# A change to a kernel

A Trainium2 kernel in Tile. Each change is traced through the code before it is run; then its result is given, and at the end why.

## The inputs

From the reference program:

~~~python
kernel_name = 'mk_conv_preact_d4_conv_nchw128_4a3cc7'
~~~

The reference program's inputs, by name, type and shape:

~~~text
x: float32 [8, 128, 64, 64]
L0_conv_conv_w: float32 [64, 64, 3, 3]
L0_conv_conv_b: float32 [64]
L0_conv_expand_w: float32 [64, 128]
L0_conv_concat_w: float32 [128, 64]
L0_conv_concat_b: float32 [64]
L0_conv_ln_g: float32 [64]
L0_conv_ln_b: float32 [64]
L0_conv_in_w: float32 [64, 256]
L0_conv_in_b: float32 [256]
L0_conv_conv1d_w: float32 [3, 128]
L0_conv_conv1d_b: float32 [128]
L0_conv_xproj_w: float32 [128, 36]
L0_conv_dt_w: float32 [4, 128]
L0_conv_dt_b: float32 [128]
L0_conv_A_log: float32 [128, 16]
L0_conv_D_ssm: float32 [128]
L0_conv_out_w: float32 [128, 64]
L0_conv_out_b: float32 [64]
L1_conv_w_down: float32 [128, 128, 9]
L1_conv_w_up: float32 [128, 128, 9]
L1_conv_w_right: float32 [128, 128, 9]
L1_conv_w_left: float32 [128, 128, 9]
L2_conv_w1: float32 [128, 128, 5, 1]
L2_conv_w3: float32 [128, 1, 3, 1]
L2_conv_w4: float32 [128, 3, 1, 8]
L3_conv_offset_w: float32 [27, 128, 3, 3]
L3_conv_offset_b: float32 [27]
L3_conv_dcn_w: float32 [128, 128, 3, 3]
L3_conv_dcn_b: float32 [128]
L3_conv_gamma: float32 [128]
L3_conv_beta: float32 [128]
~~~

## The kernel

This version passes the check below. Parts that the changes do not touch are left out, as marked.

~~~python
from contextlib import ExitStack
import numpy as np
import concourse.bass as bass
import concourse.tile as tile
from concourse import mybir
from concourse._compat import with_exitstack
from concourse.masks import make_identity
F32 = mybir.dt.float32
I32 = mybir.dt.int32
AF = mybir.ActivationFunctionType
ALU = mybir.AluOpType
PSUM = bass.MemoryType.PSUM
DRAM = bass.MemoryType.DRAM
P = 128
B, C, H, W = 8, 128, 64, 64
HW = H * W
NB2 = B // 2
GC, D, DI, N, R, KC = 64, 64, 128, 16, 4, 3
T = 512
TR = T // W
NCH = HW // T
KK = 9
SIDE = H + 3
SX = W + 4
NT = HW // P
@with_exitstack
def conv_preact_kernel(ctx: ExitStack, tc: tile.TileContext, a: dict, out: bass.AP):
# ... lines 28 to 30 left out
    const = ctx.enter_context(tc.tile_pool(name="const", bufs=1))
    dram = ctx.enter_context(tc.tile_pool(name="dram", bufs=1, space=DRAM))
    ident = const.tile([P, P], F32, name="ident")
    make_identity(nc, ident)
    gmat = const.tile([P, P], F32, name="gmat")
    nc.gpsimd.memset(gmat, 0.25)
    gview = gmat.rearrange("p (g q) -> p g q", q=4)
    nc.gpsimd.affine_select(
        out=gview, in_=gview, pattern=[[-4, 32], [0, 4]], compare_op=ALU.is_ge,
        fill=0.0, base=0, channel_multiplier=1,
    )
    nc.gpsimd.affine_select(
        out=gview, in_=gview, pattern=[[4, 32], [0, 4]], compare_op=ALU.is_ge,
        fill=0.0, base=3, channel_multiplier=-1,
    )
    eps = const.tile([P, 1], F32, name="eps")
    nc.gpsimd.memset(eps, 1e-5)
    x1d = [dram.tile([C, HW], F32, name=f"x1d{b}") for b in range(B)]
    x2d = [dram.tile([C, HW], F32, name=f"x2d{b}") for b in range(B)]
    od = [dram.tile([C, HW], F32, name=f"od{b}") for b in range(B)]
    x3d = [dram.tile([C, HW], F32, name=f"x3d{b}") for b in range(B)]
# ... lines 52 to 90 stand in the diff
def layer0(tc, a, ident, gmat, x_in, x1d, norm1):
    nc = tc.nc
    CH = 2 * T
    CR = CH // W
    NCK = HW // CH
    with ExitStack() as ctx:
        wp = ctx.enter_context(tc.tile_pool(name="l0w", bufs=1))
        w2 = ctx.enter_context(tc.tile_pool(name="l0", bufs=2))
        pu = ctx.enter_context(tc.tile_pool(name="l0u", bufs=2, space=PSUM))
        pdt = ctx.enter_context(tc.tile_pool(name="l0dt", bufs=1, space=PSUM))
        py = ctx.enter_context(tc.tile_pool(name="l0y", bufs=1, space=PSUM))
        pg = ctx.enter_context(tc.tile_pool(name="l0g", bufs=1, space=PSUM))
        def load(name, shape, *parts):
            t = wp.tile(shape, F32, name=name)
# ... lines 105 to 112 left out
        xproj_w = load("xproj_w", [DI, R + 2 * N], (ALL, a["xproj_w"]))
# ... lines 114 to 124 left out
        a_neg = load("a_neg", [DI, N], (ALL, a["A_log"]))
# ... lines 126 to 129 left out
        with tc.manual_schedule():
            nc.scalar.preload_act_table_set("exp_and_others")
            nc.vector.tensor_add(out_b, out_b, concat_b)
            eps = wp.tile([P, 1], F32, name="eps0")
            nc.gpsimd.memset(eps, 1e-5)
            def ps_g(name):
                return pg.tile([P, T], F32, tag="g", name=name)
            avg = wp.tile([P, P], F32, name="avg")
# ... lines 138 to 142 left out
            ec = wp.tile([D, D], F32, name="ec")
            nc.vector.tensor_copy(ec, ps[LO, 0:D])
            row = wp.tile([D, 1], F32, name="row")
            nc.vector.reduce_sum(row, ec, axis=mybir.AxisListType.X)
            nc.vector.tensor_scalar_mul(row, row, -1.0 / D)
            ecc = wp.tile([D, D], F32, name="ecc")
# ... lines 149 to 151 left out
            cbc = wp.tile([P, 1], F32, name="cbc")
# ... lines 153 to 160 left out
            w_k = wp.tile([P, KC, DI], F32, name="w_k")
# ... lines 162 to 164 left out
            b_xc = wp.tile([DI, KC], F32, name="b_xc")
# ... lines 166 to 168 left out
            nc.vector.tensor_scalar(b_xc, b_xc, in_b[:, 0:1], c1_b, ALU.mult, ALU.add)
            ps = ps_g("ps_dt")
            nc.tensor.matmul(ps[:, 0:DI], lhsT=xdt_t, rhs=dt_w, start=True, stop=True)
            w_dt = wp.tile([DI, DI], F32, name="w_dt")
            nc.vector.tensor_copy(w_dt, ps[:, 0:DI])
            w_bc = wp.tile([DI, 2, 8, N], F32, name="w_bc")
            for i in range(2):
                nc.vector.tensor_copy(
                    w_bc[:, i], xproj_w[:, R + i * N : R + (i + 1) * N].unsqueeze(1).to_broadcast([DI, 8, N])
# ... lines 178 to 180 left out
            quad = wp.tile([P, 32], F32, name="quad")
            nc.vector.tensor_copy(quad, ident[:, 0:32])
            for j in range(1, 4):
                nc.vector.tensor_add(quad, quad, ident[:, 32 * j : 32 * j + 32])
            m_u = wp.tile([P, 4, 8, N], F32, name="m_u")
            nc.vector.tensor_copy(
                m_u, quad.rearrange("p (r d) -> p r d", d=8).unsqueeze(3).to_broadcast([P, 4, 8, N])
            )
            m_dt = wp.tile([P, 4, 8, N], F32, name="m_dt")
            nc.vector.tensor_mul(
                m_dt, m_u, a_neg.unsqueeze(1).unsqueeze(1).to_broadcast([P, 4, 8, N])
            )
            m_y = wp.tile([P, 4, 32], F32, name="m_y")
# ... lines 194 to 202 left out
            def norm_product(mv, gm, name):
                ps = ps_g("ps_gn")
                nc.tensor.matmul(ps[:, 0:1], lhsT=gmat, rhs=mv[:, 0:1], start=True, stop=True)
# ... lines 206 to 208 left out
                nc.vector.scalar_tensor_tensor(
                    dm[:, 1:2], dm[:, 0:1], dm[:, 0:1], mv[:, 1:2], ALU.mult, ALU.add
                )
                ps = ps_g("ps_gv")
                nc.tensor.matmul(ps[:, 0:1], lhsT=gmat, rhs=dm[:, 1:2], start=True, stop=True)
                nc.vector.tensor_copy(dm[:, 2:3], ps[:, 0:1])
                return dm[:, 2:3]
            total = B * NCK
# ... lines 217 to 220 left out
            def logs(halves):
                for e, ln in halves:
                    nc.scalar.activation(ln, e, AF.Ln, bias=1.0)
                for v, _ in variances:
                    nc.scalar.activation(v, v, AF.Ln, bias=eps)
                nc.scalar.preload_act_table_set("exp_and_others")
                for v, rs in variances:
                    nc.scalar.activation(rs, v, AF.Exp, scale=-0.5)
                variances.clear()
            def at(when, what):
                events.setdefault(when, []).append(what)
            def plan_stats(b, t0):
                st = w2.tile([P, 8, 6], F32, name="st0")
                def part(i):
                    xs = w2.tile([P, T], F32, name="x_st")
                    nc.sync.dma_start(xs, x_in[b][:, i * T : (i + 1) * T])
                    at_next = lambda: nc.vector.bn_stats(st[:, i, :], xs)
                    return at_next
                def done():
                    mv = w2.tile([P, 2], F32, name="mv0")
                    nc.vector.bn_aggr(mv, st.rearrange("p a s -> p (a s)"))
                    gm = w2.tile([P, 1], F32, name="gm0")
                    rs = w2.tile([P, 1], F32, name="rs0")
                    variances.append((norm_product(mv, gm, "n0"), rs))
                    norm0[b] = gm, rs
                for i in range(8):
                    box = {}
                    at(t0 + 2 * i, lambda i=i, box=box: box.update(f=part(i)))
                    at(t0 + 2 * i + 3, lambda box=box: box["f"]())
                at(t0 + 20, done)
            def plan_chunk(c):
                b, g = c // NCK, c % NCK
                r0 = g * CR
                t0 = 16 * c
                s = S[c] = {}
                lo, hi = max(0, r0 - 1), min(H, r0 + CR + 1)
                first = lo - (r0 - 1)
                n_rows = hi - lo
                def load_x():
                    s["xr"] = w2.tile([P, CR + 2, W], F32, name="xr", bufs=4)
                    nc.sync.dma_start(
                        s["xr"][:, first : first + n_rows, :], x_in[b].rearrange("p (r w) -> p r w", w=W)[:, lo:hi, :]
                    )
                def normalize():
                    gm, rs = norm0[b]
                    s["xn"] = w2.tile([P, CR + 2, W], F32, name="xn", bufs=4)
                    sl = slice(first, first + n_rows)
                    nc.vector.tensor_scalar(s["xn"][:, sl, :], s["xr"][:, sl, :], gm, rs, ALU.subtract, ALU.mult)
                def half_x(h, rows=LO):
                    return s["xn"][rows, 1 + 8 * h : 9 + 8 * h, :].rearrange("p r w -> p (r w)")
                def t_product():
                    ps = ps_g("ps_t")
                    for h, sl in enumerate((LO, HI)):
# ... lines 274 to 276 left out
                    nc.scalar.activation(s["sq"], ps, AF.Square, bias=cbc)
                    nc.scalar.activation(s["tc"], ps, AF.Identity, bias=cbc)
                def t_var():
                    ps = ps_g("ps_var")
                    nc.tensor.matmul(ps, lhsT=avg, rhs=s["sq"], start=True, stop=True)
                    nc.scalar.copy(s["sq"], ps)
# ... lines 283 to 325 left out
                def v_exp():
                    nc.scalar.activation(s["e"], s["e"], AF.Exp, scale=-1.0)
# ... lines 328 to 330 left out
                def v_round():
                    s["w"] = w2.tile([DI, 2, T], F32, name="w", bufs=1)
                    nc.vector.tensor_scalar(s["w"], s["e"], 1.0, 1.0, ALU.add, ALU.subtract)
# ... lines 334 to 342 left out
                def bc_product(i, h):
# ... lines 344 to 349 left out
                    nc.scalar.copy(s["bc", h][:, i], ps)
                def y_gate(h):
                    y = s["y", h] = w2.tile([DI, T], F32, name="y", bufs=3)
                    nc.vector.scalar_tensor_tensor(y, s["xc"][:, h], d_ssm, s["ps_y", h], ALU.mult, ALU.add)
# ... lines 354 to 357 left out
                def conv_taps(ks):
# ... lines 359 to 361 left out
                    for k in ks:
                        dy, dx = k // 3 - 1, k % 3 - 1
                        for h, sl in enumerate((HI, LO)):
                            q0 = r0 + 8 * h
                            o0, o1 = max(0, -(q0 + dy)), min(TR, H - q0 - dy)
                            c0, c1 = max(0, -dx), min(W, W - dx)
                            nc.tensor.matmul(
                                s["ps_c"].rearrange("p (r w) -> p r w", w=W)[sl, o0:o1, c0:c1],
                                lhsT=conv[HI, k, :],
                                rhs=s["xn"][HI, 1 + 8 * h + o0 + dy : 1 + 8 * h + o1 + dy, c0 + dx : c1 + dx],
                                start=(k == 4), stop=(k == taps[-1]),
                            )
                    if taps[-1] in ks:
                        for h, sl in enumerate((HI, LO)):
                            nc.scalar.activation(
                                s["res"][HI, h], s["ps_c"][sl], AF.Relu, bias=conv_b[sl]
                            )
                def y_product():
                    ps = ps_g("ps_o")
                    for h, sl in enumerate((LO, HI)):
                        nc.tensor.matmul(ps[sl], lhsT=ec, rhs=half_x(h), start=True, stop=False)
                    for h, sl in enumerate((LO, HI)):
                        nc.tensor.matmul(ps[sl], lhsT=out_w, rhs=s["y", h], start=False, stop=True)
                    for h, sl in enumerate((LO, HI)):
                        nc.scalar.activation(s["res"][LO, h], ps[sl], AF.Relu, bias=out_b[sl])
                def out_add():
# ... lines 388 to 391 left out
                    nc.sync.dma_start(x1d[b][:, g * CH : (g + 1) * CH], res)
                def out_stats():
                    if g == 0:
                        s["st"] = w2.tile([P, 8, 6], F32, name="st1")
                    else:
                        s["st"] = S[c - 1]["st"]
                    for h in range(2):
                        nc.vector.bn_stats(s["st"][:, 2 * g + h, :], s["res"][:, h])
                def out_norm():
                    mv = w2.tile([P, 2], F32, name="mv1")
                    nc.vector.bn_aggr(mv, s["st"].rearrange("p a s -> p (a s)"))
                    variances.append((norm_product(mv, norm1[:, b, 0:1], "n1"), norm1[:, b, 1:2]))
                def also(f, *args):
                    return lambda: f(*args)
                at(t0 - 33, load_x)
                at(t0 - 27, normalize)
                at(t0 - 25, t_product)
                at(t0 - 24, t_var)
                if c == 0:
                    at(t0 - 39, also(logs, []))
                    at(t0 - 23, also(logs, []))
                at(t0 - 21, t_norm)
                at(t0 - 19, t_edge)
                for h in range(2):
                    at(t0 - 16 + h, also(xs_product, h))
                    at(t0 - 14 + h, also(z_product, h))
                    at(t0 - 11 + h, also(v_product, h))
                    at(t0 - 6 + 2 * h, also(v_sum, h))
                    for i in range(2):
                        at(t0 - 6 + 2 * h + i, also(bc_product, i, h))
                    at(t0 + 10 + 8 * h, also(y_gate, h))
                    at(t0 + 11 + 8 * h, also(y_mul, h))
                at(t0 - 13, silu)
                at(t0 - 10, v_exp)
                at(t0 - 9, v_round)
                at(t0 - 7, v_log)
                at(t0 + 14, also(conv_taps, taps[0:5]))
                at(t0 + 15, also(conv_taps, taps[5:9]))
                at(t0 + 25, y_product)
                at(t0 + 26, out_add)
                at(t0 + 30, out_stats)
                if g == NCK - 1:
                    at(t0 + 36, out_norm)
            def where(i):
                return i // 16, i // 8 % 2, i // 2 % 4, 2 * (i % 2)
            steps = {}
            def spread(i, ps, mask, src):
                c, h, r, j0 = where(i)
                for j in (0, 1):
                    q = slice(32 * (j0 + j), 32 * (j0 + j) + 32)
                    nc.tensor.matmul(
                        ps[:, j, :],
                        lhsT=mask[q, r].rearrange("p d n -> p (d n)"),
                        rhs=S[c][src][q, h, :],
                        start=True, stop=True,
                    )
            def step_u(i):
                steps[i]["bc"] = pu.tile([P, 2, T], F32, name="u_ps")
                spread(i, steps[i]["bc"], m_u, "u")
            def step_dt(i):
                steps[i] = {"dt": pdt.tile([P, 2, T], F32, name="dt_ps")}
                spread(i, steps[i]["dt"], m_dt, "dt")
            def step_decay(i):
                da = steps[i]["da"] = w2.tile([P, 2, T], F32, name="da", bufs=3)
                nc.scalar.activation(da, steps[i]["dt"], AF.Exp)
            def step_scan(i):
                c, h, r, j0 = where(i)
                s, st = S[c], steps[i]
                if r == 0 and j0 == 0:
                    s["carry", h] = w2.tile([P, 4, 4], F32, name="carry")
                nc.vector.tensor_mul(
                    st["bc"], st["bc"], s["bc", h][:, 0].unsqueeze(1).to_broadcast([P, 2, T])
                )
                hb = st["hb"] = w2.tile([P, 2, T], F32, name="hb", bufs=5)
                for j in (0, 1):
# ... lines 467 to 472 left out
                    nc.vector.tensor_tensor_scan(
                        hb[:, j, :], st["da"][:, j, :], st["bc"][:, j, :], start, ALU.mult, ALU.add
                    )
            def step_carry(i):
                c, h, r, j0 = where(i)
                nc.scalar.copy(S[c]["carry", h][:, r, j0 : j0 + 2], steps[i]["hb"][:, :, T - 1])
            def step_weigh(i):
                c, h, r, j0 = where(i)
                hb = steps[i]["hb"]
                nc.gpsimd.tensor_mul(hb, hb, S[c]["bc", h][:, 1].unsqueeze(1).to_broadcast([P, 2, T]))
            def round_sum(i):
# ... lines 484 to 486 left out
                for j in range(4):
                    nc.tensor.matmul(
                        S[c]["ps_y", h][32 * j : 32 * j + 32, :],
                        lhsT=m_y[:, r, :],
                        rhs=steps[i + j // 2]["hb"][:, j % 2, :],
# ... lines 492 to 498 left out
            for i in range(min(events), n_steps + 60):
# ... lines 500 to 502 left out
                    step_dt(i + 2)
                if 0 <= i - 1 < n_steps:
                    step_carry(i - 1)
                if 0 <= i + 2 < n_steps:
                    step_decay(i + 2)
                if 0 <= i < n_steps:
                    step_scan(i)
                if 0 <= i - 1 < n_steps:
                    step_weigh(i - 1)
                for what in events.pop(i, ()):
                    what()
                if i % 2 and 0 <= i - 3 < n_steps:
                    round_sum(i - 3)
            logs([])
# ... lines 517 to 567 stand in the diff
    nc.vector.tensor_copy(gm, ps[:, 0:1])
    nc.vector.tensor_sub(dm, mv[:, 0:1], gm)
    nc.vector.scalar_tensor_tensor(rs, dm, dm, mv[:, 1:2], ALU.mult, ALU.add)
    nc.tensor.matmul(ps[:, 1:2], lhsT=gmat, rhs=rs, start=True, stop=True)
    nc.scalar.activation(rs, ps[:, 1:2], AF.Sqrt, bias=eps)
# ... lines 573 to 589 stand in the diff
        self.tc, self.ident, self.gmat, self.eps = tc, ident, gmat, eps
        self.x2d, self.x3d, self.tables, self.norm2 = x2d, x3d, tables, norm2
        self.w2, self.pp = w2, pp
        nc = self.nc = tc.nc
        self.w1 = wp.tile([P, 5, P], F32, name="w1")
        nc.sync.dma_start(self.w1, a["w1"])
        self.w3 = wp.tile([P, 3], F32, name="w3")
        nc.sync.dma_start(self.w3, a["w3"])
        w4s = wp.tile([P, 3, 8], F32, name="w4s")
        nc.sync.dma_start(w4s, a["w4"])
        self.w4 = wp.tile([P, 3, P], F32, name="w4")
        for k in range(3):
            nc.vector.tensor_copy(
                self.w4[:, k, :].rearrange("p (i g) -> p i g", g=8),
                w4s[:, k, :].unsqueeze(1).to_broadcast([P, 16, 8]),
            )
        self.offw = wp.tile([P, KK, 32], F32, name="offw")
        nc.vector.memset(self.offw, 0.0)
        nc.sync.dma_start(self.offw[:, :, 0 : 3 * KK], a["offset_w"])
        self.offb = wp.tile([P, 1], F32, name="offb")
        nc.vector.memset(self.offb, 0.0)
        for j in range(4):
            nc.sync.dma_start(self.offb[32 * j : 32 * j + 3 * KK], a["offset_b"])
        base_i = w2.tile([P, NT, 3, 3, 2], I32, tag="fi", name="base_i", bufs=1)
        for half in range(2):
            sl = slice(half * 64, half * 64 + 64)
            nc.gpsimd.iota(
                base_i[sl, :, :, :, 0], pattern=[[2, NT], [1, 3], [0, 3]],
                base=half - 1, channel_multiplier=0,
            )
            nc.gpsimd.iota(
                base_i[sl, :, :, :, 1], pattern=[[0, NT], [0, 3], [1, 3]],
                base=-1, channel_multiplier=1,
# ... lines 623 to 629 stand in the diff
            for x0 in (0, 2 + W):
                nc.sync.dma_start(
                    tab[:, x0 : x0 + 2, :], zero.rearrange("p (x c) -> p x c", x=2)
                )
            for y, c0, c1 in ((0, 0, 2 * C), (1, 0, C), (2 + H, 0, 2 * C)):
                nc.sync.dma_start(tab[y, 2 : 2 + W, c0:c1], zero[0:W, c0:c1])
        self.done = {}
    def plan(self, b):
        nc, w2, pp = self.nc, self.w2, self.pp
        events = {}
        def at(when, f, *args):
            events.setdefault(when, []).append(lambda: f(*args))
        rows = lambda ap: ap.rearrange("p (r w) -> p r w", w=W)
        x2_rows, x3_rows = rows(self.x2d[b]), rows(self.x3d[b])
# ... lines 644 to 655 stand in the diff
            nc.scalar.activation(S["xn", g][:, sl, :], S["x2", g][:, sl, :], AF.Identity, bias=shift, scale=rs)
        def t1_product(g):
            r0 = g * TR
            first, last = (r0 + 1 if g else 0), min(H, r0 + TR + 1)
            t1 = S["t1", g] = w2.tile([P, TR + 2, W], F32, name="t1")
            if g == 0:
                nc.vector.memset(t1[:, 0, :], 0.0)
            else:
                nc.scalar.copy(t1[:, 0:2, :], S["t1", g - 1][:, TR : TR + 2, :])
            if last < r0 + TR + 1:
                nc.vector.memset(t1[:, TR + 1, :], 0.0)
            for a0, a1 in ([(0, 1)] if g == 0 else []) + [(r0 + 1, last)]:
                ps = pp.tile([P, TR, W], F32, tag="l2a", name="ps_t1")
                for k in (2, 0, 1, 3, 4):
                    o0, o1 = max(a0, 2 - k), min(a1, H + 2 - k)
# ... lines 671 to 673 left out
                    nc.tensor.matmul(
                        ps[:, o0 - a0 : o1 - a0, :],
                        lhsT=self.w1[:, k, :],
# ... lines 677 to 680 left out
                nc.scalar.copy(t1[:, a0 - r0 + 1 : a1 - r0 + 1, :], ps[:, 0 : a1 - a0, :])
        def t4_product(g):
            ps = S["t4", g] = pp.tile([P, TR, W], F32, tag="l2b", name="ps_t4")
            for k in (1, 0, 2):
                dx = 2 * (k - 1)
                c0, c1 = max(0, -dx), min(W, W - dx)
                nc.tensor.matmul(
                    ps[:, :, c0:c1],
                    lhsT=self.w4[:, k, :],
                    rhs=S["xn", g][:, 1 : 1 + TR, c0 + dx : c1 + dx],
# ... lines 691 to 693 left out
        def t3_start(g):
            acc = S["acc", g] = pp.tile([P, TR, W], F32, tag="l2a", name="ps_t3")
            nc.scalar.activation(acc, S["t1", g][:, 0:TR, :], AF.Identity, scale=self.w3[:, 0:1])
        def t3_gate(g):
            acc, t1, t4 = S["acc", g], S["t1", g], S["t4", g]
            nc.vector.scalar_tensor_tensor(acc, t1[:, 1 : 1 + TR, :], self.w3[:, 1:2], acc, ALU.mult, ALU.add)
            t3 = w2.tile([P, TR, W], F32, name="t3")
            nc.vector.scalar_tensor_tensor(t3, t1[:, 2 : 2 + TR, :], self.w3[:, 2:3], acc, ALU.mult, ALU.add)
            nc.vector.tensor_mul(t4, t3, t4)
            nc.vector.tensor_add(t3, S["x2", g][:, 1 : 1 + TR, :], t4)
            S["x3", g] = t3.rearrange("p r w -> p (r w)")
            nc.sync.dma_start(self.x3d[b][:, g * T : (g + 1) * T], S["x3", g])
        def x3_stats(g):
            if g == 0:
# ... lines 708 to 714 stand in the diff
            lo, hi = max(0, r0 - 1), min(H, r0 + HR + 1)
            S["x3h"] = w2.tile([P, HR + 2, W], F32, name="x3h", bufs=1)
            S["at"] = slice(lo - (r0 - 1), hi - (r0 - 1))
            if u:
                nc.vector.memset(S["x3h"][:, HR + 1, :], 0.0)
            nc.sync.dma_start(S["x3h"][:, S["at"], :], x3_rows[:, lo:hi, :])
        def x3_norm():
            rs, shift = S["n3"]
            v = S["x3h"][:, S["at"], :]
            nc.scalar.activation(v, v, AF.Identity, bias=shift, scale=rs)
        def tokens(t0):
            tab = self.tables[b].rearrange("(y x) c -> x y c", x=SX)
            tok = w2.tile([P, 4, 2, C], F32, name="tok")
            for j0 in (0, 2):
                ps = pp.tile([P, 2, 2, P], F32, tag="l2a", name="ps_tok")
                for j in range(2):
                    for dy in range(2):
                        r = 1 + 2 * ((t0 + j0 + j) % (NT // 2)) + dy
                        nc.tensor.transpose(
                            ps[:, j, dy, :], S["x3h"][:, r : r + 2, :].rearrange("p r w -> p (r w)"), self.ident
                        )
                nc.scalar.copy(tok[:, j0 : j0 + 2], ps)
            y0 = 2 * t0 + 2
            for r in range(2):
                nc.sync.dma_start(
                    tab[2 : 2 + W, y0 + r : y0 + r + 7 : 2, :],
                    tok[r * W : (r + 1) * W].rearrange("p j d c -> p j (d c)"),
                )
            if t0 == 0:
                nc.sync.dma_start(tab[2 : 2 + W, 1, C:], tok[0:W, 0, 0, :])
        def offsets(ks, u):
            if 4 in ks:
                S["off"] = pp.tile([P, TR, W], F32, tag="l2b", name="ps_off")
            for k in ks:
                dy, dx = k // 3 - 1, k % 3 - 1
                c0, c1 = max(0, -dx), min(W, W - dx)
                for j in range(4):
                    r0 = u * HR + j * TR
                    o0, o1 = max(0, -(r0 + dy)), min(TR, H - r0 - dy)
                    i0 = 1 + j * TR + dy
                    nc.tensor.matmul(
                        S["off"][32 * j : 32 * j + 32, o0:o1, c0:c1],
                        lhsT=self.offw[:, k, :],
                        rhs=S["x3h"][:, i0 + o0 : i0 + o1, c0 + dx : c1 + dx],
                        start=(k == 4),
# ... lines 760 to 766 stand in the diff
                nc.tensor.transpose(
                    ps[:, m].rearrange("p j o -> p (j o)"), omc[:, m * P : (m + 1) * P], self.ident
                )
            if u == 0:
                S["om"] = w2.tile([P, NT, 3 * KK], F32, name="om", bufs=1)
            om = S["om"][:, u * 16 : u * 16 + 16, :].rearrange("p (j m) o -> p m j o", m=4)
            for m in range(4):
                nc.scalar.copy(om[:, m], ps[:, m, :, 0 : 3 * KK])
# ... lines 775 to 782 stand in the diff
            nc.vector.tensor_scalar(pos, pos, -2.0, float(H), ALU.max, ALU.min)
            S["mask"] = w2.tile([P, NT, KK], F32, name="mask", bufs=1)
            nc.scalar.activation(S["mask"], S["om"][:, :, 2 * KK :], AF.Sigmoid)
        def floors():
            fi = w2.tile([P, NT, 2 * KK], I32, name="fi", bufs=1)
# ... lines 788 to 794 stand in the diff
            nc.vector.tensor_sub(S["pos"], S["pos"], S["fl"])
            nc.vector.tensor_scalar(S["up"], S["pos"], -1.0, 1.0, ALU.mult, ALU.add)
            S["wgt"] = w2.tile([P, NT, KK, 4], F32, name="wgt")
            S["idx"] = w2.tile([P, NT, KK], I32, name="idx")
            fy, fx = yx(S["fl"])
            lin = S["lin"] = w2.tile([P, NT, KK], F32, name="lin", bufs=1)
            nc.vector.scalar_tensor_tensor(lin, fy, float(SX), fx, ALU.mult, ALU.add)
            nc.vector.tensor_scalar_add(S["idx"], lin, float(2 * SX + 2))
        def weights(dy):
            lo, hi = S["up"], S["pos"]
            nc.vector.tensor_mul(S["lin"], S["mask"], yx((lo, hi)[dy])[0])
            for dx, w in enumerate((lo, hi)):
                nc.vector.tensor_mul(S["wgt"][:, :, :, 2 * dx + dy], S["lin"], yx(w)[1])
            if dy:
# ... lines 809 to 815 stand in the diff
            at(t + 2, t3_start, g)
            at(t + 3, t3_gate, g)
            at(t + 5, x3_stats, g)
        at(36, x3_load, 0)
        at(39, x3_norm_stats)
        for u in range(2):
            t = 44 + 16 * u
            if u:
                at(t - 1, x3_load, u)
            at(t, x3_norm)
            for i in range(4):
                at(t + 3 + 2 * i, tokens, 16 * u + 4 * i)
            for i, ks in enumerate(((4, 0, 1), (2, 3, 5), (6, 7, 8))):
                at(t + 4 + 2 * i, offsets, ks, u)
            at(t + 11, offsets_out, u)
        at(74, positions)
        at(76, floors)
        at(78, fractions)
        at(80, weights, 0)
# ... lines 835 to 861 stand in the diff
                out=got[:, k, :, :].rearrange("p q c -> p (q c)"),
                out_offset=None,
                in_=tab,
                in_offset=bass.IndirectOffsetOnAxis(ap=idx[:, t, k0 + k : k0 + k + 1], axis=0),
            )
        for k in range(G3):
            for q in (2, 3):
                nc.scalar.activation(
                    got[:, k, q, :], got[:, k, q, :], AF.Identity, scale=wgt[:, t, k0 + k, q : q + 1]
                )
        prod = self.pr_pool.tile([P, 2, T], F32, name="prod")
# ... lines 873 to 898 stand in the diff
        nc.scalar.activation(o, ps, AF.Identity, bias=self.dcn_b)
        if t0 % 4:
            self.later(2, self.store, b, t0 // 4, self.out)
# ... lines 902 to 910 stand in the diff
def finish(tc, a, eps, od, x3d, y_out, st, wp):
    nc = tc.nc
    E = 2 * T
    gamma = wp.tile([P, 1], F32, name="gamma")
    nc.sync.dma_start(gamma, a["gamma"])
    beta = wp.tile([P, 1], F32, name="beta")
    nc.sync.dma_start(beta, a["beta"])
    mv = wp.tile([P, 2], F32, name="bn_mv")
    nc.vector.bn_aggr(mv, st.rearrange("p a s -> p (a s)"))
    sc = wp.tile([P, 1], F32, name="bn_sc")
    nc.scalar.activation(sc, mv[:, 1:2], AF.Sqrt, bias=eps)
    nc.vector.reciprocal(sc, sc)
    nc.vector.tensor_mul(sc, sc, gamma)
    with tc.tile_pool(name="l3e", bufs=4) as ep:
        for b in range(B):
            for g in range(HW // E):
                s = slice(g * E, (g + 1) * E)
                x3 = ep.tile([P, E], F32, name="x3")
                nc.sync.dma_start(x3, x3d[b][:, s])
                v = ep.tile([P, E], F32, name="o_in")
                nc.sync.dma_start(v, od[b][:, s])
                nc.vector.tensor_scalar(v, v, mv[:, 0:1], sc, ALU.subtract, ALU.mult)
                nc.scalar.activation(v, v, AF.Identity, bias=beta)
# ... lines 934 to 936 left out
def layouts(i):
    col = lambda v: v.reshape(-1, 1)
    return {
        "x": i["x"],
        "conv_w": i["L0_conv_conv_w"].transpose(1, 2, 3, 0).reshape(GC, 9, GC),
        "conv_b": col(i["L0_conv_conv_b"]),
        "expand_t": i["L0_conv_expand_w"].transpose(1, 0),
        "concat_w": i["L0_conv_concat_w"],
        "concat_b": col(i["L0_conv_concat_b"]),
        "ln_g": col(i["L0_conv_ln_g"]),
        "ln_b": col(i["L0_conv_ln_b"]),
# ... lines 948 to 951 left out
        "conv1d_b": col(i["L0_conv_conv1d_b"]),
# ... lines 953 to 955 left out
        "dt_b": col(i["L0_conv_dt_b"]),
        "A_log": i["L0_conv_A_log"],
        "D_ssm": col(i["L0_conv_D_ssm"]),
        "out_w": i["L0_conv_out_w"],
        "out_b": col(i["L0_conv_out_b"]),
        "w_down": i["L1_conv_w_down"].transpose(1, 2, 0),
        "w_up": i["L1_conv_w_up"].transpose(1, 2, 0),
        "w_right": i["L1_conv_w_right"].transpose(1, 2, 0),
        "w_left": i["L1_conv_w_left"].transpose(1, 2, 0),
        "w1": i["L2_conv_w1"].reshape(C, C, 5).transpose(1, 2, 0),
        "w3": i["L2_conv_w3"].reshape(C, 3),
        "w4": i["L2_conv_w4"].reshape(C, 3, 8),
        "offset_w": i["L3_conv_offset_w"].reshape(3 * KK, C, KK).transpose(1, 2, 0),
        "offset_b": col(i["L3_conv_offset_b"]),
        "dcn_w": i["L3_conv_dcn_w"].reshape(C, C, KK).transpose(1, 2, 0),
        "dcn_b": col(i["L3_conv_dcn_b"]),
        "gamma": col(i["L3_conv_gamma"]),
        "beta": col(i["L3_conv_beta"]),
    }
def kernel(**inputs):
# ... lines 976 to 983 left out
    out = nc.dram_tensor("out", (B, C, H, W), F32, kind="ExternalOutput").ap()
# ... lines 985 to 987 left out
~~~

## The check

Each version is built for the chip and then run in the instruction-level simulator with its race detector on. The run must end, and the outputs must be finite and agree with the reference within bounds. A version can fail by a data race, a semaphore race, a deadlock, NaN or inf, wrong values, a read of memory that it has not written, or a refusal by the build. The simulator fills memory that was never written with NaN and refuses most reads of bytes that still belong to an earlier tile. Tile gives a tile its slot at its first write; tiles of one tag take their slots in the order in which the code first writes them, while other ready work may be reordered; a deadlock over slots is found when the kernel is built.

## Change 1, to the kernel above

~~~diff
--- before.py
+++ after.py
@@ -52,39 +52,62 @@
     tables = [dram.tile([SIDE * SX, 2 * C], F32, name=f"table{b}") for b in range(B)]
     norm1 = const.tile([P, B, 2], F32, name="norm1")
     layer0(tc, a, ident, gmat, x_in, x1d, norm1)
-    norm2 = {}
-    with tc.tile_pool(name="x", bufs=1) as xp, tc.tile_pool(name="l1", bufs=2) as w2, tc.tile_pool(
-        name="l1ps", bufs=4, space=PSUM
-    ) as pp, tc.manual_schedule():
-        X = [xp.tile([P, HW, NB2], F32, name=f"X{i}") for i in range(2)]
-        for i in range(2):
-            run(load_x(tc, w2, x1d, norm1, X[i], i))
-        run(propagate(tc, a, w2, pp, X))
-        for b in range(B):
-            st = w2.tile([P, NCH, 6], F32, name="st2")
-            run(residual(tc, w2, x1d, x2d, X[b // NB2], b, st))
-            norm2[b] = group_norm(tc, w2, pp, gmat, eps, st, "ps_gn")
-            keep = const.tile([P, 2], F32, name=f"norm2_{b}")
-            for i in range(2):
-                nc.vector.tensor_copy(keep[:, i : i + 1], norm2[b][i])
-            norm2[b] = keep[:, 0:1], keep[:, 1:2]
+    A, Z = range(NB2), range(NB2, B)
+    norm2 = const.tile([P, B, 2], F32, name="norm2")
     st = const.tile([P, B * NCH, 6], F32, name="bn_st")
-    with tc.tile_pool(name="l2w", bufs=1) as wp, tc.tile_pool(name="l2", bufs=2) as w2, tc.tile_pool(
-        name="l3", bufs=2) as w3, tc.tile_pool(name="l2ps", bufs=1, space=PSUM) as p2, tc.tile_pool(
-        name="l3ps", bufs=2, space=PSUM
-    ) as p3, tc.tile_pool(name="l3pr", bufs=1, space=PSUM) as pr, tc.manual_schedule():
+    with tc.tile_pool(name="x", bufs=1) as xp, tc.tile_pool(name="l1", bufs=2) as w1, tc.tile_pool(
+        name="l2w", bufs=1
+    ) as wp, tc.tile_pool(name="l2", bufs=2) as w2, tc.tile_pool(name="l3", bufs=2) as w3, tc.tile_pool(
+        name="l12ps", bufs=1, space=PSUM
+    ) as p2, tc.tile_pool(name="l3ps", bufs=2, space=PSUM) as p3, tc.tile_pool(
+        name="l3pr", bufs=1, space=PSUM
+    ) as pr, tc.manual_schedule():
+        X = xp.tile([P, HW, NB2], F32, name="X")
+        bank = p2.tile([P, T], F32, name="bank")
+        ps_l1 = bank[:, 0 : W * NB2].rearrange("p (w b) -> p w b", b=NB2)
+        ps_w = bank[:, W * NB2 : W * NB2 + 16 * KK].rearrange("p (i t k q) -> p i t k q", i=2, k=KK, q=2)
+        add = lambda i, b: residual(tc, w1, bank, gmat, eps, x1d, x2d, X, i, b, norm2)
+        run(load_x(tc, w1, x1d, norm1, X, A))
+        step = propagate(tc, a, w1, ps_l1, X)
+        next(step)
         two = Layer2(tc, a, ident, gmat, eps, x2d, x3d, tables, norm2, wp, w2, p2)
-        three = Layer3(tc, a, ident, tables, od, st, wp, w3, p3, pr)
+        three = Layer3(tc, a, ident, tables, od, st, wp, w3, p3, pr, ps_w)
+        run(step)
+        run(add(0, A[0]))
+        N = two.TICKS
         plans = {}
         for b in range(B):
             for when, what in two.plan(b).items():
-                plans.setdefault(b * two.TICKS + when, []).extend(what)
-        for n in range(min(plans), (B + 1) * two.TICKS):
-            b, i = n // two.TICKS - 1, n % two.TICKS
+                plans.setdefault(b * N + when, []).extend(what)
+        ahead = []
+        def spread(thread, steps, first, last):
+            ahead.append((thread, steps, first, last))
+        for i in (1, 2, 3):
+            spread(add(i, A[i]), NCH + 1, 12 * i - 12, 12 * i)
+        spread(load_x(tc, w1, x1d, norm1, X, Z), NB2 * NCH, 36, 52)
+        n_l1 = 4 * (H - 1)
+        L1A, L1Z = 56, NB2 * N - 28
+        spread(add(0, Z[0]), NCH + 1, L1Z, L1Z + 16)
+        for i in (1, 2, 3):
+            spread(add(i, Z[i]), NCH + 1, L1Z + 16 * i, L1Z + 16 * i + 16)
+        step = propagate(tc, a, w1, ps_l1, X)
+        taken = {}
+        for n in range(min(plans), (B + 1) * N):
+            b, i = n // N - 1, n % N
+            l1 = [(min(max(m - L1A, 0), L1Z - L1A) * n_l1) // (L1Z - L1A) for m in (n, n + 1)]
+            l1 = l1[1] - l1[0]
+            if l1:
+                next(step)
             if b >= 0:
-                three.tick(b, i, two.done[b])
+                three.tick(b, i, two.done[b], 1 if n < L1Z else 2)
+            if l1:
+                next(step)
             for f in plans.pop(n, ()):
                 f()
+            for k, (thread, steps, first, last) in enumerate(ahead):
+                while first <= n and taken.get(k, 0) < -(-steps * min(n + 1 - first, last - first) // (last - first)):
+                    taken[k] = taken.get(k, 0) + 1
+                    next(thread)
         while three.late:
             three.tick()
     finish(tc, a, eps, od, x3d, y_out, st, const)
@@ -517,51 +540,45 @@
 def run(thread):
     for _ in thread:
         pass
-def load_x(tc, pool, x1d, norm1, X, group):
+def load_x(tc, pool, x1d, norm1, X, batches):
     nc = tc.nc
-    E = 2 * T
-    for i in range(NB2):
-        b = group * NB2 + i
+    for i, b in enumerate(batches):
         gm, rs = norm1[:, b, 0:1], norm1[:, b, 1:2]
         shift = pool.tile([P, 1], F32, name="shift")
         nc.vector.scalar_tensor_tensor(shift, gm, -1.0, rs, ALU.mult, ALU.mult)
-        for s in range(0, HW, E):
-            x = pool.tile([P, E], F32, name="x1_in", bufs=4)
-            nc.sync.dma_start(x, x1d[b][:, s : s + E])
-            nc.scalar.activation(X[:, s : s + E, i], x, AF.Identity, bias=shift, scale=rs)
-        yield
-def propagate(tc, a, wp, psum, X):
+        for s in range(0, HW, T):
+            x = pool.tile([P, T], F32, name="x1", bufs=4)
+            nc.sync.dma_start(x, x1d[b][:, s : s + T])
+            nc.scalar.activation(X[:, s : s + T, i], x, AF.Identity, bias=shift, scale=rs)
+            yield
+def propagate(tc, a, wp, ps, X):
     nc = tc.nc
     K, PAD = 9, 4
     for name in ("w_down", "w_up", "w_right", "w_left"):
-        w = wp.tile([P, K, P], F32, tag="w_dir", name=name, bufs=2)
+        w = wp.tile([P, K, P], F32, tag="w_dir", name=name, bufs=1)
         nc.sync.dma_start(w, a[name])
-        if name in ("w_down", "w_up"):
-            views = [v.rearrange("p (h w) b -> p h w b", w=W) for v in X]
-        else:
-            views = [v.rearrange("p (h w) b -> p w h b", w=W) for v in X]
+        order = "p (h w) b -> p h w b" if name in ("w_down", "w_up") else "p (h w) b -> p w h b"
+        v = X.rearrange(order, w=W)
         reverse = name in ("w_up", "w_left")
         for s in range(1, H):
             cur = H - 1 - s if reverse else s
             prev = cur + 1 if reverse else cur - 1
-            for v in views:
-                ps = psum.tile([P, W, NB2], F32, name="ps_l1")
-                for k in [PAD] + [k for k in range(K) if k != PAD]:
-                    c0, c1 = max(0, PAD - k), min(W, W + PAD - k)
-                    nc.tensor.matmul(
-                        ps[:, c0:c1, :],
-                        lhsT=w[:, k, :],
-                        rhs=v[:, prev, c0 + k - PAD : c1 + k - PAD, :],
-                        start=(k == PAD),
-                        stop=(k == K - 1),
-                    )
-                nc.vector.scalar_tensor_tensor(v[:, cur], ps, 0.0, v[:, cur], ALU.max, ALU.add)
-                yield
-def group_norm(tc, pool, psum, gmat, eps, st, tag):
+            for k in [PAD] + [k for k in range(K) if k != PAD]:
+                c0, c1 = max(0, PAD - k), min(W, W + PAD - k)
+                nc.tensor.matmul(
+                    ps[:, c0:c1, :],
+                    lhsT=w[:, k, :],
+                    rhs=v[:, prev, c0 + k - PAD : c1 + k - PAD, :],
+                    start=(k == PAD),
+                    stop=(k == K - 1),
+                )
+            yield
+            nc.vector.scalar_tensor_tensor(v[:, cur], ps, 0.0, v[:, cur], ALU.max, ALU.add)
+            yield
+def group_norm(tc, pool, ps, gmat, eps, st):
     nc = tc.nc
     mv = pool.tile([P, 2], F32, name="gn_mv")
     nc.vector.bn_aggr(mv, st.rearrange("p a s -> p (a s)"))
-    ps = psum.tile([P, T], F32, tag=tag, name="gn_ps")
     nc.tensor.matmul(ps[:, 0:1], lhsT=gmat, rhs=mv[:, 0:1], start=True, stop=True)
     n = pool.tile([P, 4], F32, name="gn", bufs=4)
     gm, rs, shift, dm = (n[:, i : i + 1] for i in range(4))
@@ -573,17 +590,21 @@
     nc.vector.reciprocal(rs, rs)
     nc.vector.scalar_tensor_tensor(shift, gm, -1.0, rs, ALU.mult, ALU.mult)
     return rs, shift
-def residual(tc, pool, x1d, x2d, X, b, st):
+def residual(tc, pool, ps, gmat, eps, x1d, x2d, X, i, b, norm2):
     nc = tc.nc
+    st = pool.tile([P, NCH, 6], F32, name="st2")
     for g in range(NCH):
         s = slice(g * T, (g + 1) * T)
-        x1 = pool.tile([P, T], F32, name="x1", bufs=4)
-        nc.sync.dma_start(x1, x1d[b][:, s])
-        x2 = pool.tile([P, T], F32, name="x2", bufs=4)
-        (nc.vector if g % 2 else nc.gpsimd).tensor_add(x2, x1, X[:, s, b % NB2])
-        nc.sync.dma_start(x2d[b][:, s], x2)
-        nc.vector.bn_stats(st[:, g, :], x2)
+        x = pool.tile([P, T], F32, name="x1", bufs=4)
+        nc.sync.dma_start(x, x1d[b][:, s])
+        nc.gpsimd.tensor_add(x, x, X[:, s, i])
+        nc.sync.dma_start(x2d[b][:, s], x)
+        nc.vector.bn_stats(st[:, g, :], x)
         yield
+    norm = group_norm(tc, pool, ps, gmat, eps, st)
+    for k in range(2):
+        nc.vector.tensor_copy(norm2[:, b, k : k + 1], norm[k])
+    yield
 class Layer2:
     TICKS = 96
     def __init__(self, tc, a, ident, gmat, eps, x2d, x3d, tables, norm2, wp, w2, pp):
@@ -623,7 +644,7 @@
             )
         self.base = wp.tile([P, NT, 2 * KK], F32, name="base")
         nc.vector.tensor_copy(self.base, base_i.rearrange("p t i j c -> p t (i j c)"))
-        zero = wp.tile([SIDE, 4 * C], F32, name="zero")
+        zero = w2.tile([SIDE, 4 * C], F32, tag="x3h", name="zero", bufs=1)
         nc.vector.memset(zero, 0.0)
         for b in range(B):
             tab = tables[b].rearrange("(y x) c -> y x c", x=SX)
@@ -644,12 +665,12 @@
         S = {}
         def x2_load(g):
             lo, hi = max(0, g * TR - 1), min(H, g * TR + TR + 3)
-            S["x2", g] = w2.tile([P, TR + 4, W], F32, name="x2", bufs=3)
+            S["x2", g] = w2.tile([P, TR + 4, W], F32, name="x2")
             at_ = lo - (g * TR - 1)
             nc.sync.dma_start(S["x2", g][:, at_ : at_ + hi - lo, :], x2_rows[:, lo:hi, :])
             S["in", g] = lo, hi, at_
         def x2_norm(g):
-            rs, shift = self.norm2[b]
+            rs, shift = (self.norm2[:, b, i : i + 1] for i in range(2))
             lo, hi, at_ = S["in", g]
             S["xn", g] = w2.tile([P, TR + 4, W], F32, name="xn2")
             sl = slice(at_, at_ + hi - lo)
@@ -708,7 +729,8 @@
                 S["st"] = w2.tile([P, NCH, 6], F32, name="st3")
             nc.vector.bn_stats(S["st"][:, g, :], S["x3", g])
         def x3_norm_stats():
-            S["n3"] = group_norm(self.tc, w2, pp, self.gmat, self.eps, S["st"], "l2a")
+            ps = pp.tile([P, T], F32, tag="l2a", name="gn_ps")
+            S["n3"] = group_norm(self.tc, w2, ps, self.gmat, self.eps, S["st"])
         HR = H // 2
         def x3_load(u):
             r0 = u * HR
@@ -760,7 +782,7 @@
                         stop=(k == KK - 1),
                     )
         def offsets_out(u):
-            omc = w2.tile([P, T], F32, name="omc", bufs=1)
+            omc = w2.tile([P, T], F32, tag="t3", name="omc")
             nc.scalar.activation(omc, S["off"].rearrange("p r w -> p (r w)"), AF.Identity, bias=self.offb)
             ps = pp.tile([P, 4, 4, 32], F32, tag="l2a", name="ps_om")
             for m in range(4):
@@ -775,8 +797,8 @@
         def yx(ap):
             v = ap.rearrange("p t (k c) -> p t k c", c=2)
             return v[:, :, :, 0], v[:, :, :, 1]
-        def tile18(name):
-            return w2.tile([P, NT, 2 * KK], F32, name=name, bufs=1)
+        def tile18(name, tag=None):
+            return w2.tile([P, NT, 2 * KK], F32, tag=tag or name, name=name, bufs=1)
         def positions():
             pos = S["pos"] = tile18("pos")
             nc.vector.tensor_add(pos, S["om"][:, :, 0 : 2 * KK], self.base)
@@ -788,7 +810,7 @@
             nc.vector.tensor_copy(fi, S["pos"])
             fl = S["fl"] = tile18("fl")
             nc.vector.tensor_copy(fl, fi)
-            up = S["up"] = tile18("up")
+            up = S["up"] = tile18("up", "fi")
             nc.vector.tensor_tensor(up, fl, S["pos"], ALU.is_gt)
             nc.vector.tensor_sub(fl, fl, up)
         def fractions():
@@ -809,7 +831,7 @@
                 self.done[b] = S["idx"], S["wgt"]
         for g in range(NCH):
             t = 4 * g
-            at(t - 6, x2_load, g)
+            at(t - 4, x2_load, g)
             at(t - 2, x2_norm, g)
             at(t, t1_product, g)
             at(t + 1, t4_product, g)
@@ -835,27 +857,28 @@
         at(82, weights, 1)
         return events
 class Layer3:
-    PAIR, G3, WT = 2, 3, 16
-    def __init__(self, tc, a, ident, tables, od, st, wp, w2, pp, pr_pool):
+    PAIR, G3, WT = 2, 3, 4
+    def __init__(self, tc, a, ident, tables, od, st, wp, w2, pp, pr_pool, ps_w):
         nc = self.nc = tc.nc
         self.ident, self.tables, self.od, self.st = ident, tables, od, st
-        self.w2, self.pp, self.pr_pool = w2, pp, pr_pool
+        self.w2, self.pp, self.pr_pool, self.ps_w = w2, pp, pr_pool, ps_w
         self.dcn_w = wp.tile([P, KK, P], F32, name="dcn_w")
         nc.sync.dma_start(self.dcn_w, a["dcn_w"])
         self.dcn_b = wp.tile([P, 1], F32, name="dcn_b")
         nc.sync.dma_start(self.dcn_b, a["dcn_b"])
+        self.samp = {}
         self.late = {}
         self.n = 0
     def later(self, ticks, f, *args):
         self.late.setdefault(self.n + ticks, []).append(lambda: f(*args))
-    def gather(self, b, t, k0, idx, wgt):
+    def gather(self, b, t, k0, idx, wgt, halves):
         nc, G3 = self.nc, self.G3
         if k0 == 0 and t % self.WT == 0:
-            self.wps = self.pp.tile([P, self.WT, KK, 2], F32, name="wps", bufs=1)
+            self.wps = self.ps_w[:, t // self.WT % 2]
             nc.scalar.copy(self.wps, wgt[:, t : t + self.WT, :, 0:2])
-        if k0 == 0 and t % self.PAIR == 0:
-            self.samp = self.w2.tile([P, KK, self.PAIR * P], F32, name="samp")
-        got = self.w2.tile([P, G3, 4, C], F32, name="got", bufs=7)
+        if t % self.PAIR == 0:
+            self.samp[k0] = self.w2.tile([P, G3, self.PAIR * P], F32, name="samp", bufs=4)
+        got = self.w2.tile([P, G3, 4, C], F32, name="got", bufs=6)
         tab = self.tables[b]
         for k in range(G3):
             nc.gpsimd.indirect_dma_start(
@@ -873,26 +896,35 @@
         prod = prod[:, :, 0 : G3 * C].rearrange("p q (k c) -> p k q c", c=C)
         w = self.wps[:, t % self.WT, k0 : k0 + G3, :]
         nc.vector.tensor_mul(prod, got[:, :, 0:2, :], w.unsqueeze(3).to_broadcast([P, G3, 2, C]))
-        nc.vector.tensor_add(got[:, :, 0:2, :], prod, got[:, :, 2:4, :])
-        self.later(1, self.turn, got, self.samp, k0, t % self.PAIR * P)
-        if k0 + G3 == KK and t % self.PAIR == self.PAIR - 1:
-            self.later(3, self.convolve, b, t + 1 - self.PAIR, self.samp)
-    def turn(self, got, samp, k0, col):
+        if halves == 2:
+            nc.vector.tensor_add(got[:, :, 0:2, :], prod, got[:, :, 2:4, :])
+        else:
+            nc.vector.tensor_add(prod[:, :, 0, :], prod[:, :, 0, :], got[:, :, 2, :])
+            nc.vector.tensor_add(got[:, :, 1, :], prod[:, :, 1, :], got[:, :, 3, :])
+            nc.vector.tensor_add(got[:, :, 0, :], prod[:, :, 0, :], got[:, :, 1, :])
+        self.later(1, self.turn, halves, got, self.samp[k0], t % self.PAIR * P)
+        if t % self.PAIR == self.PAIR - 1:
+            self.later(2, self.convolve, b, t + 1 - self.PAIR, k0, self.samp[k0])
+    def turn(self, halves, got, samp, col):
         nc = self.nc
         ps = self.pp.tile([P, self.G3, P], F32, name="ps_s")
         for k in range(self.G3):
-            for q in range(2):
+            for q in range(halves):
                 nc.tensor.matmul(
-                    ps[:, k, :], lhsT=got[:, k, q, :], rhs=self.ident, start=(q == 0), stop=(q == 1)
+                    ps[:, k, :], lhsT=got[:, k, q, :], rhs=self.ident, start=(q == 0), stop=(q == halves - 1)
                 )
-        nc.scalar.copy(samp[:, k0 : k0 + self.G3, col : col + P], ps)
-    def convolve(self, b, t0, samp):
+        nc.scalar.copy(samp[:, :, col : col + P], ps)
+    def convolve(self, b, t0, k0, samp):
         nc, N2 = self.nc, self.PAIR * P
-        ps = self.pp.tile([P, N2], F32, name="ps_o", bufs=1)
-        for k in range(KK):
+        if k0 == 0:
+            self.ps_o = self.pp.tile([P, N2], F32, name="ps_o", bufs=1)
+        ps = self.ps_o
+        for k in range(k0, k0 + self.G3):
             nc.tensor.matmul(
-                ps, lhsT=self.dcn_w[:, k, :], rhs=samp[:, k, :], start=(k == 0), stop=(k == KK - 1)
+                ps, lhsT=self.dcn_w[:, k, :], rhs=samp[:, k - k0, :], start=(k == 0), stop=(k == KK - 1)
             )
+        if k0 + self.G3 < KK:
+            return
         if t0 % 4 == 0:
             self.out = self.w2.tile([P, T], F32, name="o_out")
         o = self.out[:, t0 % 4 * P : t0 % 4 * P + N2]
@@ -902,9 +934,9 @@
     def store(self, b, g, out):
         self.nc.sync.dma_start(self.od[b][:, g * T : (g + 1) * T], out)
         self.nc.vector.bn_stats(self.st[:, b * NCH + g, :], out)
-    def tick(self, b=None, i=0, data=None):
+    def tick(self, b=None, i=0, data=None, halves=2):
         if b is not None:
-            self.gather(b, i // 3, i % 3 * self.G3, *data)
+            self.gather(b, i // 3, i % 3 * self.G3, *data, halves)
         for f in self.late.pop(self.n, ()):
             f()
         self.n += 1
~~~

### Trace

1. Hunks in order.
- Main body: layer 1 merges with layers 2 and 3 under one `manual_schedule`. There is one `X` instead of two, and `norm2` becomes one const tile. A new PSUM tile `bank` holds `ps_l1` (columns 0 to 255), `ps_w` (256 to 399) and the group-norm columns 0 and 1. A tick loop interleaves generators.
- `load_x`: takes a batch range, chunks of `T`, tag `x1`, one yield per chunk.
- `propagate`: one view, `w_dir` with `bufs=1`, two yields per row.
- `group_norm`: receives `ps`.
- `residual`: in-place add on GpSimd, then the norm written to `norm2`.
- `zero`: moves to tag `x3h`.
- `x2`: 2 slots, `norm2` sliced.
- `x3_norm_stats`: allocates its own `l2a` tile.
- `omc`: moves to tag `t3`.
- `tile18` gains a tag, and `up` moves to tag `fi`.
- `x2_load`: moves to `t - 4`.
- `Layer3`: `WT = 4`, `samp` per tap group (4 slots), `got` 6 slots, `halves`, `convolve` split in three.

2. PSUM banks. `p2` has `bank`, `l2a`, `l2b` (3). `p3` has `ps_s` twice and `ps_o` once (3). `pr` has `prod` of `[P, 2, T]` (2). The total is 8 of 8. `ps_w` spans 16·9 = 144 columns = 2·4·9·2, which matches the rearrange, and ends at column 400 of 512.

3. SBUF bytes per partition.
- `X`: 65536.
- `l1`: `x1` 8192, `w_dir` 4608, `st2` 384, small tiles about 300; about 13500.
- `l2w`: 2560 + 1536 + 1152 + 2304 + 4608 and small tiles; about 12400.
- `l2`: `x2` 6144, `xn2` 6144, `t1` 5120, `t3` 4096, `x3h` 8704, `tok` 8192, `om` 3456, `pos`, `fl`, `fi` 6912, `mask` 1152, `lin` 1152, `wgt` 9216, `idx` 2304, small about 700; about 63300.
- `l3`: `got` 36864, `samp` 12288, `o_out` 4096; 53248.
- `const`: 1024 + 1536 and small tiles; about 2800.
The sum is about 210800 against roughly 212992 usable (208 KiB). It fits, with about 2 KiB to spare for padding.

4. Do the written-bits in `bank` disturb anything? The Trainium skill ("PSUM — Partial Sum Buffer") states that a starting matmul clears the bits of the bank and leaves data alone. `ps_w` is written by `nc.scalar.copy` and read by VectorE, so it is unaffected. Each row's nine matmuls are issued with no yield between them, and `k == PAD` covers the full width. The group-norm matmuls are single `start=True, stop=True` writes. Could one overwrite an unread `ps_l1`? Both `next(step)` calls fall in one tick, before plans and `ahead`, so the add has read the row first. The early `next(step)` is followed by `run(step)` before `add(0, A[0])`. Tile orders different engines on one tile's bank. No clash arises here.

5. Generator counts. `L1Z = 4·96 − 28 = 356` and `n_l1 = 252` over 300 ticks, so the increment is 0 or 1 and sums to 252. That gives 504 `next` calls for 504 yields. The last step has n = 355. `residual` yields 9 = `NCH + 1` times and `load_x` yields 32. No generator is run past its end.

6. Reuse of `X`. The adds for batches 1, 2, 3 run on ticks 0–11, 12–23 and 24–35. `load_x` for `Z` writes on ticks 36–51, and propagation starts at 56. Batch 4's add runs on ticks 356–371, while its first `x2_load` is at 380 and `x2_norm` at 382. Batch 5's add ends at 387 and is needed at 476. Batch 7's ends at 419. Batch 1's norm is written at tick 11 or earlier and read at 94. Each `x2d` and `norm2` slice has its writer first. The `rs, shift` order matches `norm[k]`.

7. Does `x2` deadlock with two slots? `x2_load(g)` is at 4g − 4 and needs the slot of g − 2, last read in `t3_gate(g − 2)` at 4g − 5. That is one tick earlier, so the slot is free.

8. `omc` on tag `t3`: the `t3` tiles are finished by tick 33 and `omc` is written at 55 and 71. `zero` on tag `x3h` is read only by the constructor's DMAs, and the first `x3_load` is at tick 36. Both close.

9. Does `up` on tag `fi`, one slot, work? The constructor's `base_i` is released by its copy into `base`. In `floors`, `fi` is written, read by `nc.vector.tensor_copy(fl, fi)`, and then `up` is first written by the `is_gt`, which reads `fl` and `pos` only. `up` is read through `weights(1)` at tick 82, and the next batch's `fi` comes at 96 + 76. One printed line of `floors` allocates `fi`; the others in the diff show no later use of it.

10. `ps_w`. Half `t // 4 % 2` is rewritten every 8 tiles. All reads of it are in `gather`, in program order before the rewrite. `t % WT` stays below 4. ScalarE writes float32 to PSUM, which is legal. `tensor_mul(prod, got, w)` has one PSUM input.

11. The `halves == 1` arm. Line one has `prod[0]` (PSUM) plus `got[2]` (SBUF) into PSUM. Line two has `prod[1]` plus `got[3]` into `got[1]`, whose old value the multiply has already consumed. Line three has `prod[0]` plus `got[1]` into `got[0]`. Each has at most one PSUM input, and the sum holds all four corners. `turn` then transposes `got[:, k, 0]` with start and stop both true. `halves` is passed along with its own `got`, so the switch at n = 356 is per gather.

12. `samp` and `convolve`. With m the first tick of a pair, `samp[0]`, `samp[3]` and `samp[6]` are created at m, m+1, m+2 and first written by `turn` at m+1, m+2, m+3. The second tile's gathers are at m+3 to m+5, their turns at m+4 to m+6, and the convolves at m+5 to m+7. The next pair's first writes come at m+7, m+8 and m+9. The first takes the fourth slot; the second needs the slot released at m+5; the third needs the one released at m+6. The tiles are captured as arguments, so rebinding the dictionary is harmless.

13. `ps_o` stays open over m+5 to m+7 in its own bank, while `turn` uses `ps_s`. It is evacuated at m+7, and the next group starts at m+11. `start` is at k = 0 and `stop` at k = 8. `got` lives one tick against six slots.

14. `w_dir` with one slot: the next direction's DMA waits for the last matmul of the previous direction, issued a tick earlier. The inputs of that matmul all precede the DMA in program order, so no cycle forms. The `x1` tag's four slots are each released within their own step. The GpSimd add touches SBUF only.

15. Weighing. No step found an unordered access, an unwritten read or a slot cycle. The tightest point is SBUF space, about 2 KiB under the limit, where padding could bring a refusal. The riskiest new access is the group norm writing `bank[:, 0:2]` over `ps_l1`. It is closed by the second `if l1: next(step)`, which issues the row's read before any `ahead` thread runs. The version is expected to pass.

Verdict before the run: it passes the check (chance of passing: 74 in 100).

### Result

The version passed the check. It also gave the right result on a Trainium2 chip.

## Why change 1 passed

A near version deadlocked:

~~~text
DeadlockException: Deadlock detected!
Tile gn_ps_15732 (needed by I-15733, InstMatmult from kernel.py::581) is waiting for a slot of tag 'l2a' of pool 'l12ps' (bufs=1); all of that tag's slots are held by ps_t3_15726.
If the tiles on a line above must be live at the same time, raise bufs= for their tag or give some of them another tag.
  line 1012, in kernel: with tile.TileContext(nc) as tc:
~~~

From that version to this one (the hunks that bear on the fault; 3 others are left out):

~~~diff
--- before.py
+++ after.py
@@ -66,10 +66,12 @@
         bank = p2.tile([P, T], F32, name="bank")
         ps_l1 = bank[:, 0 : W * NB2].rearrange("p (w b) -> p w b", b=NB2)
-        ps_o = bank[:, W * NB2 :]
-        add = lambda i, b: residual(tc, w1, p2, gmat, eps, x1d, x2d, X, i, b, norm2)
+        ps_w = bank[:, W * NB2 : W * NB2 + 16 * KK].rearrange("p (i t k q) -> p i t k q", i=2, k=KK, q=2)
+        add = lambda i, b: residual(tc, w1, bank, gmat, eps, x1d, x2d, X, i, b, norm2)
         run(load_x(tc, w1, x1d, norm1, X, A))
+        step = propagate(tc, a, w1, ps_l1, X)
+        next(step)
         two = Layer2(tc, a, ident, gmat, eps, x2d, x3d, tables, norm2, wp, w2, p2)
-        three = Layer3(tc, a, ident, tables, od, st, wp, w3, p3, pr, ps_o)
-        run(propagate(tc, a, w1, ps_l1, X))
+        three = Layer3(tc, a, ident, tables, od, st, wp, w3, p3, pr, ps_w)
+        run(step)
         run(add(0, A[0]))
         N = two.TICKS
@@ -574,9 +576,8 @@
             nc.vector.scalar_tensor_tensor(v[:, cur], ps, 0.0, v[:, cur], ALU.max, ALU.add)
             yield
-def group_norm(tc, pool, psum, gmat, eps, st, tag):
+def group_norm(tc, pool, ps, gmat, eps, st):
     nc = tc.nc
     mv = pool.tile([P, 2], F32, name="gn_mv")
     nc.vector.bn_aggr(mv, st.rearrange("p a s -> p (a s)"))
-    ps = psum.tile([P, T], F32, tag=tag, name="gn_ps")
     nc.tensor.matmul(ps[:, 0:1], lhsT=gmat, rhs=mv[:, 0:1], start=True, stop=True)
     n = pool.tile([P, 4], F32, name="gn", bufs=4)
@@ -590,5 +591,5 @@
     nc.vector.scalar_tensor_tensor(shift, gm, -1.0, rs, ALU.mult, ALU.mult)
     return rs, shift
-def residual(tc, pool, psum, gmat, eps, x1d, x2d, X, i, b, norm2):
+def residual(tc, pool, ps, gmat, eps, x1d, x2d, X, i, b, norm2):
     nc = tc.nc
     st = pool.tile([P, NCH, 6], F32, name="st2")
@@ -601,5 +602,5 @@
         nc.vector.bn_stats(st[:, g, :], x)
         yield
-    norm = group_norm(tc, pool, psum, gmat, eps, st, "l2a")
+    norm = group_norm(tc, pool, ps, gmat, eps, st)
     for k in range(2):
         nc.vector.tensor_copy(norm2[:, b, k : k + 1], norm[k])
@@ -729,5 +730,6 @@
             nc.vector.bn_stats(S["st"][:, g, :], S["x3", g])
         def x3_norm_stats():
-            S["n3"] = group_norm(self.tc, w2, pp, self.gmat, self.eps, S["st"], "l2a")
+            ps = pp.tile([P, T], F32, tag="l2a", name="gn_ps")
+            S["n3"] = group_norm(self.tc, w2, ps, self.gmat, self.eps, S["st"])
         HR = H // 2
         def x3_load(u):
~~~

The weak place is the group norm at the end of `residual`, which now runs between layer 2's ticks.

In the near version it took `gn_ps` from tag `l2a`, which has one slot. `t3_start` writes `ps_t3` into that slot at tick 4g + 2, and `t3_gate` reads it at 4g + 3. The ninth step of `add(1, A[1])` falls on tick 10, since ceil(9·11/12) = 9, after `t3_start(2)` in the same tick.

The message states the rule: `gn_ps` waits for a slot of `l2a`, and `ps_t3` holds it. It does not name the caller or the rest of the cycle. Likely `nc.vector.tensor_copy(gm, ps[:, 0:1])` waits for that matmul while standing, under `tc.manual_schedule()`, ahead of the VectorE reads in `t3_gate` that would free the slot. The build found this, so no program resulted.

The passing version hands over `bank` in `residual(tc, w1, bank, ...)`, so this norm asks for no slot. By the code, it cannot overwrite an unread `ps_l1`: the interleaved rows run on ticks 57 to 355, the norms on 10, 22, 34 and from 370 on, and `run(step)` precedes `add(0, A[0])`.

`x3_norm_stats` still takes `gn_ps` from `l2a`. Its tick protects it: 39 lies after the last `t3_gate` (31) and before the first `tokens` (47).

The trace in hindsight. Step 4 decided it: the norm's matmuls in `bank` meet no unread row and leave the data of `ps_w` alone. The trace never walked the single `l2a` slot, where the near version deadlocked, so it did not show what passing `bank` avoids, nor that tick 39 is free.

Step 6 has several false ticks, none affecting the order. "propagation starts at 56": the first row is at 57, since 252 // 300 = 0. "Batch 5's add ends at 387": 386. "Batch 7's ends at 419": 418. The adds given as "0–11, 12–23 and 24–35" and "356–371" likewise end one tick sooner, at 10, 22, 34 and 370. Step 14's "issued a tick earlier" is also false: in the interleaved pass the previous direction's last matmul is two ticks before the next `w_dir` DMA (130 and 132 at the first change), which leaves the order as the step argued.

Step 3's limit rested on an approximate figure and guessed small tiles; the build settles that SBUF and the eight banks fit.

To carry over. When a stage is interleaved into another stage's tick schedule, list every one-slot tag it allocates from, compute the exact tick of each first write, and check that no tile of that tag is then between its write and its last read.
